# A change to a kernel

A Trainium2 kernel in raw Bass. Each change is traced through the code before it is run; then its result is given, and at the end why.

## The inputs

From the reference program:

~~~python
kernel_name = 'mk_xattn_seq_d2_seqx_r4_294ca2'
~~~

The reference program's inputs, by name, type and shape:

~~~text
x: float32 [16, 112, 320]
ctx_768: float32 [16, 375, 192]
L0_xattn_Wq: float32 [320, 320]
L0_xattn_Wk: float32 [192, 320]
L0_xattn_Wv: float32 [192, 320]
L0_xattn_Wq_ca: float32 [4, 320]
L0_xattn_Wk_ca: float32 [192, 320]
L0_xattn_Wv_ca: float32 [192, 320]
L0_xattn_Wout: float32 [320, 320]
L0_xattn_b_out: float32 [320]
L1_xattn_Wq: float32 [320, 320]
L1_xattn_Wk: float32 [192, 320]
L1_xattn_Wv: float32 [192, 320]
L1_xattn_Wo: float32 [320, 320]
L1_xattn_bo: float32 [320]
~~~

## The kernel

This version passes the check below. Parts that the changes do not touch are left out, as marked.

~~~python
from contextlib import ExitStack
import concourse.bass as bass
from concourse import mybir
F32 = mybir.dt.float32
F32R = mybir.dt.float32r
ALU = mybir.AluOpType
ACT = mybir.ActivationFunctionType
AX = mybir.AxisListType.X
B, SQ, HID = 16, 112, 320
SK, CAD, NTOK = 375, 192, 4
SKE = SK - NTOK
SKP = SK + 1
H0, D0 = 8, 40
H1, D1 = 20, 16
KC, NKC = 125, 3
P = 128
# ... lines 17 to 24 left out
C_WO0 = C_WO1 + 3 * HID
C_ALL = C_WO0 + 3 * HID
SLOTS, LAG, GROUP = 7, 2, 4
# ... lines 28 to 52 stand in the diff
    for i in range(SLOTS):
        if i < SLOT_L1 and t < B:
            SCORED[t, i] = (0, t, i)
        elif i >= SLOT_L1 and t >= 1:
            SCORED[t, i] = (1, t - 1, i - SLOT_L1)
GROUPS = list(SCORED.values())
NUMBER = {g: n for n, g in enumerate(GROUPS)}
def filled(name, b):
    return AT[name, b] + 1
def bank(name, b):
    return AT[name, b] % 2
def drained(name, b):
    return AT[name, b] // 2 + 1
def scored_at(t, i, before=0):
    n = SLOTS * t + i - before
    return SCORED.get((n // SLOTS, n % SLOTS))
# ... lines 69 to 81 stand in the diff
        def sb(name, shape, dt=F32):
            return ctx.enter_context(nc.sbuf_tensor(name, shape, dt))
        def sem(name):
            return ctx.enter_context(nc.semaphore(name))
# ... lines 86 to 88 left out
        stage = sb("stage", [P, 4, NKC, SKP])
        PT = arena[:, 0:2688].rearrange("p (s k n) -> p s k n", s=2, k=NKC)
# ... lines 91 to 94 left out
        k0_stack = sb("k0_stack", [P, H0, SKP], F32R)
        k1_stack = [sb(f"k1_stack{i}", [P, H1 // 2, SKP], F32R) for i in range(2)]
        v0 = sb("v0", [P, NKC, H0 * 64])
        v1 = [sb(f"v1_{i}", [P, NKC, H1 * 32]) for i in range(2)]
        ctx_raw = sb("ctx_raw", [P, 2, SKP])
        ctx_hi = [sb(f"ctx_hi{i}", [P, 2, SKP], F32R) for i in range(2)]
        ctx_lo = [sb(f"ctx_lo{i}", [P, SKP], F32R) for i in range(2)]
        x_raw = sb("x_raw", [P, 3, SQ])
        x_hi = sb("x_hi", [P, 3, SQ], F32R)
# ... lines 104 to 110 stand in the diff
        o0T = sb("o0T", [P, 4, SQ])
        o1T = sb("o1T", [P, G1, SQ])
        hn0 = sb("hn0", [SQ, HID])
        hn1 = sb("hn1", [SQ, HID])
        x1 = sb("x1", [SQ, HID])
        x1b = [sb(f"x1b{i}", [SQ, HID]) for i in range(2)]
# ... lines 117 to 120 left out
        gst = sb("gst", [96, HID], F32R)
# ... lines 122 to 131 left out
        negmax = sb("negmax", [SQ, 2, GROUP])
# ... lines 133 to 140 left out
        p3T = sb("p3T", [96, SQ], F32R)
# ... lines 142 to 149 left out
        g_hi, g_lo = (v1[i][:, 0:2, :].rearrange("p k n -> p (k n)").rearrange("p (m n) -> p m n", m=4)
# ... lines 151 to 164 left out
        bankS = ctx.enter_context(nc.psum_tensor("bankS", [P, 2, 512], F32))
        bankST = ctx.enter_context(nc.psum_tensor("bankST", [P, NKC, 512], F32))
        bankO = ctx.enter_context(nc.psum_tensor("bankO", [P, 512], F32))
        bankX = [ctx.enter_context(nc.psum_tensor(f"bankX{i}", [P, 512], F32)) for i in range(2)]
        bank_mT = bankO[0:GROUP, 0:SQ]
        gq_banks = [bankST[:, 2, :], bankO[:, :], bankS[:, 0, :], bankS[:, 1, :]]
        g_banks = [bankST[:, 0, :], bankST[:, 1, :], bankST[:, 2, :], bankO[:, :]]
# ... lines 172 to 174 left out
        bd_loaded = sem("bd_loaded")
        bias_loaded = sem("bias_loaded")
        const_loaded = sem("const_loaded")
# ... lines 178 to 183 stand in the diff
        gq_done = sem("gq_done")
        gq_drained = sem("gq_drained")
        g_done = sem("g_done")
        g_rounded = sem("g_rounded")
        g_split = sem("g_split")
        g_stored = sem("g_stored")
        g_loaded = sem("g_loaded")
# ... lines 191 to 198 left out
        max_done = sem("max_done")
        mT_done = sem("mT_done")
        mT_copied = sem("mT_copied")
# ... lines 202 to 208 stand in the diff
        unit_filled = sem("unit_filled")
        bank_drained = [sem(f"bank_drained{i}") for i in range(2)]
        k1_rounded = sem("k1_rounded")
# ... lines 212 to 218 left out
        x_split = sem("x_split")
        ctx_split = sem("ctx_split")
# ... lines 221 to 233 left out
        out_stored = [sem(f"out_stored{i}") for i in range(2)]
# ... lines 235 to 247 left out
        def _(sp):
# ... lines 249 to 254 left out
            def load_x(b):
                if b > 0:
                    sp.wait_ge(x_split, b)
                    sp.wait_ge(ca_split, b)
                    sp.wait_ge(unit_filled, filled("W2", b - 1))
                sp.dma_start(x_raw[:, :, :].rearrange("p c q -> p (c q)").unsqueeze(1), xT_cols[:, b:b + 1, :])\
                    .then_inc(x_loaded, 16)
                sp.dma_start(ca_raw[:, :].unsqueeze(1), caS_cols[:, b:b + 1, :]).then_inc(ca_loaded, 16)
            def load_ctx(b):
                if b > 0:
                    sp.wait_ge(ctx_split, b)
                sp.dma_start(ctx_raw[:, :, :].rearrange("p c n -> p (c n)").unsqueeze(1), ctx_cols[:, b:b + 1, :])\
                    .then_inc(ctx_loaded, 16)
            def load_xp(b):
                if b > 0:
                    sp.wait_ge(xb_ready, b)
                    sp.wait_ge(unit_filled, filled("PV2", b - 1))
                sp.dma_start(xp[:, :].unsqueeze(1), xp_cols[:, b:b + 1, :]).then_inc(xp_loaded, 16)
            def stack_k0(b, rs):
                if b == 0:
                    sp.wait_ge(zeroed, 4)
                else:
                    sp.wait_ge(st_done, NUMBER[0, b - 1, 1] + 1)
                sp.wait_ge(bank_drained[bank("K0_2", b)], drained("K0_2", b))
                for r in rs:
                    nch = 3 if r < 2 else 2
                    for part, src in enumerate((k0_lo, k0_hi, k0_hi)):
                        to = D0 * part
                        sp.dma_start(k0_stack[to:to + D0, r:r + 3 * (nch - 1) + 1:3, :].bitcast(F32),
                                     src[D0 * r:D0 * r + D0, 0:nch, :]).then_inc(k0_stacked, 16)
            def stack_k1(b, rs):
                if b == 0:
                    sp.wait_ge(zeroed, 4)
                elif b >= 2:
                    sp.wait_ge(st_done, NUMBER[1, b - 2, G1 - 1] + 1)
                sp.wait_ge(bank_drained[bank("K1_2", b)], drained("K1_2", b))
                for r in rs:
                    for dst, src in k1_moves(b, r):
                        sp.dma_start(dst, src).then_inc(k1_stacked[b % 2], 16)
            sp.dma_start(cst[:, :], consts).then_inc(const_loaded, 16)
            sp.dma_start(bd[:, :, :], bd96).then_inc(bd_loaded, 16)
# ... lines 296 to 299 left out
            sp.dma_start(caT_sb[:, :, :], caT).then_inc(w_ca_loaded, 16)
            sp.dma_start(wca, w_ca).then_inc(w_ca_loaded, 16)
            load_xp(0)
            load_weights(4)
            load_weights(3)
            sp.wait_ge(w_split, 2)
            sp.dma_start(wqT_sb, wqT).then_inc(w_qT_loaded, 16)
            load_weights(2)
            sp.dma_start(bias_sb[:, :, :], bias).then_inc(bias_loaded, 16)
# ... lines 309 to 341 stand in the diff
        def _(pool):
            def rounded(hi, src):
                rows, cols = src.shape
                return nc.gpsimd.tensor_tensor(hi, src, one[0:rows, :].broadcast_to((rows, cols)), ALU.mult)
            def split_ca(b):
                pool.wait_ge(ca_loaded, 16 * (b + 1))
                if b > 0:
                    pool.wait_ge(unit_filled, filled("S2_1", b - 1))
                rounded(ca_st[:, :], ca_raw[:, :]).then_inc(pool_chain, 1)
                pool.wait_ge(pool_chain, 5 * b + 1)
                nc.gpsimd.tensor_tensor(ca_st[32:64, :], ca_raw[32:64, :], ca_st[32:64, :].bitcast(F32),
                                        ALU.subtract).then_inc(ca_split, 1)
            def split_x(b):
                pool.wait_ge(x_loaded, 16 * (b + 1))
                pool.wait_ge(ca_split, b + 1)
                if b > 0:
                    pool.wait_ge(unit_filled, filled("q0", b - 1))
                rounded(x_hi[:, :, :].rearrange("p c q -> p (c q)"),
                        x_raw[:, :, :].rearrange("p c q -> p (c q)")).then_inc(pool_chain, 1)
                pool.wait_ge(pool_chain, 5 * b + 2)
                nc.gpsimd.tensor_tensor(x_lo[:, :, :], x_raw[:, 0:2, :], x_hi[:, 0:2, :].bitcast(F32),
                                        ALU.subtract).then_inc(pool_chain, 1)
                pool.wait_ge(pool_chain, 5 * b + 3)
                nc.gpsimd.tensor_tensor(x_hi[64:128, 2, :], x_raw[64:128, 2, :],
                                        x_hi[64:128, 2, :].bitcast(F32), ALU.subtract).then_inc(x_split, 1)
# ... lines 367 to 388 left out
            def normalise2(b):
                pool.wait_ge(rsum2_done, b + 1)
                pool.wait_ge(w2_expanded if b == 0 else ctx_split, b + 1)
                nc.gpsimd.tensor_tensor(prob2[0:SQ], prob2[0:SQ],
                                        rsum2[:, :].unsqueeze(2).broadcast_to((SQ, H0, SQ)),
                                        ALU.mult).then_inc(prob2_ready, 1)
# ... lines 395 to 410 left out
            def stack_k1(b, rs):
                if b >= 2:
                    pool.wait_ge(st_done, NUMBER[1, b - 2, G1 - 1] + 1)
                pool.wait_ge(bank_drained[bank("K1_2", b)], drained("K1_2", b))
                for r in rs:
                    for dst, src in k1_moves(b, r):
                        pool.dma_start(dst, src).then_inc(k1_stacked_pool[b % 2], 16)
            nc.gpsimd.memset(qn[:, :].bitcast(F32), 0.0).then_inc(zeroed, 1)
            pool.wait_ge(const_loaded, 16)
            split_ca(0)
            split_x(0)
            split_ctx(0)
            expand_w2(0)
            for tile in (k0_stack, *k1_stack):
# ... lines 425 to 448 stand in the diff
                        nc.gpsimd.memset(v1[i][:, :, :].rearrange("p k (h d) -> p k h d", d=32)[:, :, :, D1:D1 + 1],
# ... lines 450 to 455 stand in the diff
                if t + 2 < B:
                    split_ca(t + 2)
                    split_x(t + 2)
        @block.scalar
        def _(act):
            def round_weights(i):
                act.wait_ge(w_loaded[i], 16)
                nc.scalar.activation(weight_part(i, WH), raw_weights[i], ACT.Copy).then_inc(w_rounded, 1)
# ... lines 464 to 469 left out
            def exps(g):
                layer, b, k = g
                n = NUMBER[g]
                dst = PT[:, n % 2]
                act.wait_ge(st_done, n + 1)
                if n >= 2:
                    act.wait_ge(pv_done, n - 1)
                if layer == 0:
                    nc.scalar.activation(dst[0:KC, 0:2, :], bankST[0:KC, 0:2, 0:GROUP * SQ], ACT.Exp)
                    nc.scalar.activation(dst[0:KC - NTOK, 2, :], bankST[0:KC - NTOK, 2, 0:GROUP * SQ], ACT.Exp)\
                        .then_inc(exp_done, 1)
                else:
                    nc.scalar.activation(dst[0:KC], bankST[0:KC, :, 0:GROUP * SQ], ACT.Exp).then_inc(exp_done, 1)
            def place_m(g):
                layer, b, k = g
                n = NUMBER[g]
                src = mT[:, n % MT_BUFS, :].bitcast(F32)
# ... lines 487 to 496 stand in the diff
                for h in range(4 * half, 4 * half + 4):
                    last = nc.scalar.activation(prob2[0:SQ, h, :], X[0:SQ, (h % 4) * SQ:(h % 4 + 1) * SQ], ACT.Exp,
                                                bias=negmax2[:, h:h + 1], accum_out=sum2[:, h:h + 1])
                last.then_inc(bank_drained[bank(f"S2_{half}", b)], 1)
            def unit(name, b):
                X = bankX[bank(name, b)]
                free = bank_drained[bank(name, b)]
# ... lines 504 to 510 left out
                if kind == "S3":
                    act.wait_ge(bank_drained[bank("S3", b)], drained("S3", b))
# ... lines 513 to 544 left out
                elif kind == "q0":
                    if b == 0:
                        act.wait_ge(zeroed, 1)
                    dst = qn[:, 0:H0 * 120].rearrange("p (h a d) -> p h a d", h=H0, a=3)[:, :, 0:3:2, :]
                    src = X[0:SQ, 0:HID].rearrange("p (h d) -> p h d", h=H0).unsqueeze(2)
                    nc.scalar.activation(dst, src.broadcast_to((SQ, H0, 2, D0)), ACT.Copy, scale=SCALE0)\
                        .then_inc(q0_rounded, 1)
                elif kind == "q1":
                    dst = qn[:, :].rearrange("p (h a d) -> p h a d", h=H1, a=4)[:, :, 0:3:2, :]
                    src = X[0:SQ, 0:HID].rearrange("p (h d) -> p h d", h=H1).unsqueeze(2)
                    nc.scalar.activation(dst, src.broadcast_to((SQ, H1, 2, D1)), ACT.Copy, scale=SCALE1)\
                        .then_inc(q1_rounded, 1)
                elif kind == "q0T":
                    if b >= 1:
                        act.wait_ge(st_done, NUMBER[0, b - 1, i] + 1)
                    nc.scalar.activation(q0T[0:M_ROW0, 4 * i:4 * i + 4, :].rearrange("p h q -> p (h q)"),
# ... lines 561 to 570 stand in the diff
                    nc.scalar.activation(w2s[:, :], X[0:96, 0:SQ], ACT.Copy, scale=SCALE0).then_inc(w2_rounded, 1)
                elif kind == "T2":
                    nc.scalar.activation(prob2T[0:SQ, 4 * i:4 * i + 4, :].rearrange("p h q -> p (h q)"),
                                         X[0:SQ, 0:4 * SQ], ACT.Copy).then_inc(free, 1)
                elif kind == "PV2":
                    nc.scalar.activation(hs1T.rearrange("p c q -> p (c q)"), X[:, 0:4 * SQ], ACT.Copy)\
                        .then_inc(free, 1)
                elif kind in ("hn0T", "hn1T", "x1T"):
                    nc.scalar.activation(act_hi[:, 0:2, :].rearrange("p c q -> p (c q)"), X[:, 0:2 * SQ], ACT.Copy)
                    nc.scalar.activation(act_hi[0:64, 2, :], X[0:64, 2 * SQ:3 * SQ], ACT.Copy)\
                        .then_inc(t_rounded, 1)
                elif kind == "p3T":
                    nc.scalar.activation(p3T[:, :], X[0:96, 0:SQ], ACT.Copy).then_inc(free, 1)
            def round_p3(b):
                act.wait_ge(p3_ready, b + 1)
                src = p3[:, :, :].rearrange("p h n -> p (h n)").unsqueeze(1)
                nc.scalar.activation(p3w[:, 0:3:2, :].bitcast(F32R), src.broadcast_to((SQ, 2, H0 * NTOK)), ACT.Copy)\
                    .then_inc(p3_rounded, 1)
# ... lines 589 to 591 left out
            unit("q0", 0)
            for i in range(3):
                unit(f"K0_{i}", 0)
            exps2(0, 0)
            exps2(0, 1)
            unit("q0T_0", 0)
            unit("q0T_1", 0)
            round_weights(2)
# ... lines 600 to 625 stand in the diff
                dve.wait_ge(w_rounded, {0: 1, 1: 2, 2: 3, 3: 4, 4: 5}[i])
                nc.vector.tensor_tensor(weight_part(i, WL), raw_weights[i], weight_part(i, WH).bitcast(F32),
                                        ALU.subtract).then_inc(w_split, 1)
            def drain_token_products():
                for n, dst in enumerate((k2bd, v2bd)):
                    dve.wait_ge(token_done, n + 1)
                    for c in range(3):
                        rows = P if c < 2 else 64
                        src = bankST[0:rows, n, c * 64:c * 64 + 64]
                        mask = mask3[0:rows, c, :]
                        if n == 0:
                            last = nc.vector.tensor_tensor(
# ... lines 638 to 640 left out
                        else:
                            last = nc.vector.tensor_tensor(
# ... lines 643 to 646 left out
                    last.then_inc(token_drained, 1)
            def drain_query_keys(m):
                dve.wait_ge(gq_done, m + 1)
                nc.vector.tensor_scalar(gq[:, m, :].rearrange("p (b h k) -> p h b k", b=B, h=H0),
                                        gq_banks[m].rearrange("p (h b k) -> p h b k", h=H0, b=B), SCALE0, None,
                                        ALU.mult).then_inc(gq_drained, 1)
            def split_g(m):
# ... lines 654 to 656 left out
                nc.vector.tensor_tensor(g_lo[:, m, :].bitcast(F32R), g_banks[m][:, 0:HID], g_hi[:, m, :],
                                        ALU.subtract).then_inc(g_split, 1)
            def scaled_lo(dst, src, scale, hi):
                return nc.vector.scalar_tensor_tensor(out=dst, in0=src, scalar=scale, in1=hi, op0=ALU.mult,
                                                      op1=ALU.subtract)
            def maximum(g, pair):
# ... lines 663 to 671 stand in the diff
                dve.wait_ge(mT_done, n + 1)
                nc.vector.tensor_copy(mT[:, n % MT_BUFS, :], bank_mT).then_inc(mT_copied, 1)
            def copy_o(g):
                layer, b, k = g
                n = NUMBER[g]
                dve.wait_ge(pv_done, n + 1)
                if layer == 0:
                    dst, src = o0T[:, 2 * k:2 * k + 2, :].rearrange("p c q -> p (c q)"), bankO[:, 0:2 * SQ]
                else:
                    at = (2 + n % 2) * SQ
                    dst, src = o1T[:, k, :], bankO[:, at:at + SQ]
                nc.vector.tensor_copy(dst, src).then_inc(o_copied, 1)
            def normalised(name, b, dst, X, heads, width, d, rec, ready):
                dve.wait_ge(unit_filled, filled(name, b))
                src = X[0:SQ, 0:heads * width].rearrange("p (h w) -> p h w", h=heads)
                nc.vector.reciprocal(rec.unsqueeze(2), src[:, :, d:d + 1]).then_inc(rec_done, 1)
# ... lines 688 to 691 left out
            def unit(name, b):
                X = bankX[bank(name, b)]
                free = bank_drained[bank(name, b)]
                kind, _, i = name.partition("_")
                i = int(i or 0)
                if kind == "K1":
                    dve.wait_ge(k1_rounded, 3 * b + i + 1)
                    rows = P if i < 2 else 64
                    nc.vector.tensor_tensor(k1_lo[0:rows, i, :].bitcast(F32R), X[0:rows, 0:SKP],
                                            k1_hi[0:rows, i, :], ALU.subtract).then_inc(free, 1)
                elif kind == "K0":
                    dve.wait_ge(k0_rounded, 3 * b + i + 1)
                    rows = 120 if i < 2 else 80
                    nc.vector.tensor_tensor(k0_lo[0:rows, i, :].bitcast(F32R), X[0:rows, 0:SKP],
                                            k0_hi[0:rows, i, :], ALU.subtract).then_inc(free, 1)
                elif kind == "q0":
                    dve.wait_ge(q0_rounded, b + 1)
                    parts = qn[:, 0:H0 * 120].rearrange("p (h a d) -> p h a d", h=H0, a=3)
                    scaled_lo(parts[:, :, 1, :], X[0:SQ, 0:HID].rearrange("p (h d) -> p h d", h=H0), SCALE0,
                              parts[:, :, 0, :].bitcast(F32)).then_inc(free, 1)
                elif kind == "q1":
                    dve.wait_ge(q1_rounded, b + 1)
# ... lines 714 to 719 stand in the diff
                elif kind == "S2":
                    dve.wait_ge(unit_filled, filled(name, b))
                    nc.vector.tensor_reduce(negmax2[:, 4 * i:4 * i + 4],
                                            X[0:SQ, 0:4 * SQ].rearrange("p (h k) -> p h k", h=4), axis=AX,
                                            op=ALU.max, negate=True).then_inc(max2_done, 1)
                elif kind == "S3":
                    dve.wait_ge(unit_filled, filled(name, b))
                    sc = X[0:SQ, 0:H0 * NTOK].rearrange("p (h k) -> p h k", h=H0)
                    nc.vector.tensor_reduce(negmax3[:, :], sc, axis=AX, op=ALU.max, negate=True)\
                        .then_inc(p3_vec, 1)
                    dve.wait_ge(p3_vec, 3 * b + 1)
                    nc.vector.tensor_tensor(p3[:, :, :], sc,
                                            negmax3[:, :].unsqueeze(2).broadcast_to((SQ, H0, NTOK)), ALU.add)\
                        .then_inc(free, 1)
# ... lines 734 to 757 left out
            def reciprocal2(b):
                dve.wait_ge(bank_drained[bank("S2_0", b)], drained("S2_0", b))
                dve.wait_ge(bank_drained[bank("S2_1", b)], drained("S2_1", b))
                nc.vector.reciprocal(rsum2[:, :], sum2[:, :]).then_inc(rsum2_done, 1)
            def normalise3(b):
                dve.wait_ge(exp3_done, b + 1)
                nc.vector.reduce_sum(sum3[:, :], p3[:, :, :], axis=AX).then_inc(p3_vec, 1)
                dve.wait_ge(p3_vec, 3 * b + 2)
                nc.vector.reciprocal(rsum3[:, :], sum3[:, :]).then_inc(p3_vec, 1)
                dve.wait_ge(p3_vec, 3 * b + 3)
                nc.vector.tensor_tensor(p3[:, :, :], p3[:, :, :],
                                        rsum3[:, :].unsqueeze(2).broadcast_to((SQ, H0, NTOK)), ALU.mult)\
                    .then_inc(p3_ready, 1)
            def split_p3(b):
                dve.wait_ge(p3_rounded, b + 1)
                nc.vector.tensor_tensor(p3w[:, 1, :].bitcast(F32R), p3[:, :, :].rearrange("p h n -> p (h n)"),
                                        p3w[:, 0, :], ALU.subtract).then_inc(p3_split, 1)
# ... lines 775 to 778 left out
            unit("q0", 0)
            for i in range(3):
                unit(f"K0_{i}", 0)
            unit("S2_0", 0)
            unit("S2_1", 0)
            drain_token_products()
            reciprocal2(0)
            for m in range(4):
                drain_query_keys(m)
# ... lines 788 to 818 stand in the diff
            def token_products():
                pe.wait_ge(w_ca_loaded, 32)
                for n in range(2):
                    for c in range(3):
                        m = P if c < 2 else 64
                        for a in range(2):
                            k = P if a == 0 else 64
                            last = nc.tensor.matmul(bankST[0:m, n, c * 64:c * 64 + 64],
                                                    wca[0:k, a, n * HID + c * P:n * HID + c * P + m],
                                                    caT_sb[0:k, a, :], start=(a == 0), stop=(a == 1))
                    last.then_inc(token_done, 1)
            spans = [(0, 0, 4, True, False), (1, 3, 4, False, True), (1, 4, 7, True, False), (2, 6, 7, False, True),
                     (2, 7, 8, True, True)]
            def query_keys(m):
# ... lines 833 to 835 left out
                for c, h0, h1, start, stop in spans:
                    k = P if c < 2 else 64
                    cols = slice(h0 * B * NTOK, h1 * B * NTOK)
                    last = nc.tensor.matmul(gq_banks[m][:, cols], wqT_sb[0:k, c, m * P:m * P + P], k2bd[0:k, c, cols],
                                            start=start, stop=stop)
                last.then_inc(gq_done, 1)
            def out_values(m):
# ... lines 843 to 847 left out
                for c in range(3):
                    k = P if c < 2 else 64
                    last = nc.tensor.matmul(g_banks[m][:, 0:HID], v2bd[0:k, c, m * P:m * P + P], wo0_raw[0:k, c, :],
                                            start=(c == 0), stop=(c == 2))
                last.then_inc(g_done, 1)
            def in_parts(dst, passes):
                for n, (lhs, rhs) in enumerate(passes):
                    last = nc.tensor.matmul(dst, lhs, rhs, start=(n == 0), stop=(n == len(passes) - 1))
                return last
            def unit(name, b):
                X = bankX[bank(name, b)]
                kind, _, i = name.partition("_")
                i = int(i or 0)
                if AT[name, b] >= 2:
                    pe.wait_ge(bank_drained[bank(name, b)], drained(name, b) - 1)
                if kind in ("K0", "K1"):
                    hi, lo = ctx_hi[b % 2], ctx_lo[b % 2]
                    if kind == "K0" and i == 0:
                        pe.wait_ge(ctx_split, b + 1)
                        if b == 0:
                            pe.wait_ge(w_split, 2)
# ... lines 869 to 871 left out
                    a, c = slice(at, at + m), slice(KV_COLS + at, KV_COLS + at + m)
                    last = in_parts(X[0:m, 0:SKP], [
                        (WH[:, a], hi[:, 0, :]), (WH[:, a], lo[:, :]), (WL[:, a], hi[:, 0, :]),
                        (WH[:, c], hi[:, 1, :]), (WL[:, c], hi[:, 1, :])])
                elif kind in ("V0", "V1"):
# ... lines 877 to 882 left out
                    last = in_parts(X[0:KC, 0:HID], [
# ... lines 884 to 963 left out
                elif kind == "T2":
                    if i == 0:
                        pe.wait_ge(prob2_ready, b + 1)
                    for h in range(4):
                        last = nc.tensor.transpose(X[0:SQ, h * SQ:h * SQ + SQ], prob2[0:SQ, 4 * i + h, :],
                                                   ident[0:SQ, 0:SQ])
                elif kind == "PV2":
# ... lines 971 to 973 left out
                    for h in range(H0):
                        last = nc.tensor.matmul(X[64 * (h % 2):64 * (h % 2) + 64, (h // 2) * SQ:(h // 2 + 1) * SQ],
                                                xp[:, 64 * h:64 * h + 64], prob2T[0:SQ, h, :],
                                                start=True, stop=True)
                elif kind == "S3":
# ... lines 979 to 981 left out
                    for c in range(4):
                        last = nc.tensor.matmul(X[0:SQ, 0:32], hs1T[:, c, :], gq[:, c, 32 * b:32 * b + 32],
                                                start=(c == 0), stop=(c == 3))
                last.then_inc(unit_filled, 1)
            def scores(g, pair):
                layer, b, k = g
                n = NUMBER[g]
                if n > 0 or pair > 0:
                    pe.wait_ge(max_done, 2 * n + pair)
                else:
                    pe.wait_ge(gq_drained, 4)
                if pair == 0 and layer == 0:
                    if k == 0:
                        pe.wait_ge(k0_stacked, 16 * DMAS_K0 * (b + 1))
                    pe.wait_ge(bank_drained[bank(f"q0T_{k}", b)], drained(f"q0T_{k}", b))
                if pair == 0 and layer == 1:
# ... lines 998 to 1000 left out
                    pe.wait_ge(bank_drained[bank(f"q1T_{k // 2}", b)], drained(f"q1T_{k // 2}", b))
                for j in range(2):
                    h = GROUP * k + 2 * pair + j
                    if layer == 0:
# ... lines 1005 to 1013 stand in the diff
                pe.wait_ge(max_done, 2 * n + 2)
                if n > 0:
                    pe.wait_ge(mT_copied, n)
                else:
                    pe.wait_ge(g_split, 4)
                if attended > 0:
                    pe.wait_ge(o_copied, attended)
                nc.tensor.transpose(bank_mT, negmax[:, n % 2, :], ident[0:SQ, 0:SQ]).then_inc(mT_done, 1)
            def shifted_scores(g):
                layer, b, k = g
                n = NUMBER[g]
                if layer == 0:
                    pe.wait_ge(m0_placed, 16 * (G0 * b + k + 1))
                else:
                    pe.wait_ge(m1_placed, 16 * (G1 * b + k + 1))
                if n > 0:
                    pe.wait_ge(exp_done, n)
                if layer == 0:
# ... lines 1032 to 1056 stand in the diff
                n = NUMBER[g]
                pe.wait_ge(exp_done, n + 1)
                pe.wait_ge(mT_copied, transposed)
                if n > 0:
                    pe.wait_ge(o_copied, n)
                if k == 0:
                    for i in range(NKC):
                        pe.wait_ge(bank_drained[bank(f"V{layer}_{i}", b)], drained(f"V{layer}_{i}", b))
                src = PT[:, n % 2]
# ... lines 1066 to 1069 left out
                for c, j in at_once:
                    h = GROUP * k + j
                    if layer == 0:
                        keys = KC if c < 2 else KC - NTOK
                        dst = bankO[64 * (j % 2):64 * (j % 2) + 64, (j // 2) * SQ:(j // 2 + 1) * SQ]
                        v = v0[0:keys, c, 64 * h:64 * h + 64]
                    else:
                        keys = KC
# ... lines 1078 to 1085 stand in the diff
                unit(name, 0)
            token_products()
            unit("q0T_0", 0)
            unit("q0T_1", 0)
            for m in range(4):
# ... lines 1091 to 1098 stand in the diff
                unit(f"V0_{i}", 0)
            attended = transposed = 0
            for t in ITERATIONS:
                for i in range(SLOTS):
# ... lines 1103 to 1121 stand in the diff
    import numpy as np
    import concourse.bacc as bacc
    from concourse.bass_utils import run_bass_kernel_spmd
    f = np.float32
    def rows3(w):
        return np.stack([w[..., 0:128, :], w[..., 128:256, :],
                         np.concatenate([w[..., 256:320, :]] * 2, axis=-2)], axis=-2)
# ... lines 1129 to 1147 left out
    first, rest = np.arange(128), np.tile(np.arange(128, 192), 2)
# ... lines 1149 to 1182 left out
~~~

## The check

Each version is built for the chip and then run in the instruction-level simulator with its race detector on. The run must end, and the outputs must be finite and agree with the reference within bounds. A version can fail by a data race, a semaphore race, a deadlock, NaN or inf, wrong values, a read of memory that it has not written, or a refusal by the build. The simulator fills memory that was never written with NaN and refuses most reads of bytes that still belong to an earlier tile.

## Change 1, to the kernel above

~~~diff
--- before.py
+++ after.py
@@ -28,25 +28,27 @@
 G0, G1 = H0 // GROUP, H1 // GROUP
 SLOT_L1 = 2
 M_ROW0, M_ROW1 = 3 * D0, 3 * D1
+ROWS1 = 64 + 3 * D1
 DMAS_K0, DMAS_K1 = 9, 12
 MT_BUFS = 4
 UNITS = [
-    ([("W2", 1), ("V1_0", -1)], [("q1T_0", -1), ("V1_1", -1), ("q1T_1", -1)]),
-    ([("V1_2", -1), ("q1T_2", -1), ("K1_0", 0)], [("N1a", -2), ("q0", 1), ("p3T", 0)]),
-    ([("K1_1", 0), ("N1b", -2), ("S2_0", 1)], [("hn1T", -2), ("K1_2", 0), ("S2_1", 1)]),
-    ([("K0_0", 1), ("q0T_0", 1)], [("K0_1", 1), ("out1", -2)]),
-    ([("N0", 0), ("K0_2", 1), ("q0T_1", 1)], [("hn0T", 0), ("T2_0", 1), ("V0_0", 1)]),
-    ([("T2_1", 1), ("out0", 0), ("V0_1", 1)], [("x1T", 0), ("PV2", 1)]),
-    ([("q1", 0), ("S3", 1)], [("V0_2", 1)]),
+    ([("V1_0", -1)], [("q1T_0", -1)], [("V1_1", -1)], [("W2", 1), ("PV2", 0)]),
+    ([("q1T_1", -1), ("V1_2", -1)], [("q1T_2", -1)], [("q0", 1)], [("N1a", -2), ("K1_0", 0)]),
+    ([("K1_1", 0)], [("S3", 0)], [("N1b", -2), ("S2_0", 1)], [("K1_2", 0)]),
+    ([("S2_1", 1)], [("K0_0", 1)], [("hn1T", -2), ("q0T_0", 1)], [("K0_1", 1)]),
+    ([("K0_2", 1)], [("N0", 0), ("p3T", 0)], [("out1", -2)], [("q0T_1", 1)]),
+    ([("hn0T", 0)], [("V0_0", 1)], [("out0", 0)], [("T2_0", 1)]),
+    ([("x1T", 0)], [("V0_1", 1), ("T2_1", 1)], [("q1", 0)], [("V0_2", 1)]),
 ]
-FIRST_UNITS = ["W2", "q0", "K0_0", "K0_1", "K0_2", "S2_0", "S2_1", "q0T_0", "q0T_1", "T2_0", "T2_1", "PV2", "S3",
+PHASES = range(4)
+FIRST_UNITS = ["W2", "q0", "K0_0", "K0_1", "K0_2", "S2_0", "S2_1", "q0T_0", "q0T_1", "T2_0", "T2_1",
                "V0_0", "V0_1", "V0_2"]
 ITERATIONS = range(0, B + 2)
 def units_of(t, i, phase):
     return [(name, t + off) for name, off in UNITS[i][phase]
             if 0 <= t + off < B and not (off == 1 and t < 0)]
 ORDER = [(name, 0) for name in FIRST_UNITS] + [
-    u for t in ITERATIONS for i in range(SLOTS) for phase in (0, 1) for u in units_of(t, i, phase)]
+    u for t in ITERATIONS for i in range(SLOTS) for phase in PHASES for u in units_of(t, i, phase)]
 AT = {u: n for n, u in enumerate(ORDER)}
 SCORED = {}
 for t in range(B + 1):
@@ -69,13 +71,6 @@
 def heads_of(g):
     layer, _, k = g
     return range(GROUP * k, GROUP * k + GROUP)
-def m_column(layer, j):
-    return j if layer == 0 else 2 * (j % 2) + j // 2
-def st_place(layer, j, c):
-    if layer == 0:
-        return c, SQ * j
-    odd, pair = j % 2, j // 2
-    return (odd, SQ * (2 * c + pair)) if c < 2 else (2, SQ * (2 * odd + pair))
 def xattn_kernel(nc, xT, xpad, ctxT, caS, caT, w_all, w_ca, wqT, bd96, consts, bias, out):
     g_rows = nc.dram_tensor("g_rows", [B, 3, 32, HID], F32, kind="Internal").ap()
     with ExitStack() as ctx:
@@ -104,7 +99,8 @@
         x_lo = sb("x_lo", [P, 2, SQ], F32R)
         qn = sb("qn", [SQ, H1 * 64], F32R)
         q0T = sb("q0T", [P, H0, SQ], F32R)
-        q1T = [sb(f"q1T{i}", [P, H1 // 2, SQ], F32R) for i in range(2)]
+        q1T = sb("q1T", [P, H1 // 2, 2, SQ], F32R)
+        odd_rows = sb("odd_rows", [P, 1])
         xp = sb("xp", [SQ, H0 * 64])
         act_hi = sb("act_hi", [P, 3, SQ], F32R)
         act_lo = sb("act_lo", [P, 2, SQ], F32R)
@@ -178,6 +174,9 @@
         w_rounded = sem("w_rounded")
         w_split = sem("w_split")
         zeroed = sem("zeroed")
+        q1T_zeroed = sem("q1T_zeroed")
+        q1T_cleared = sem("q1T_cleared")
+        q1T_rounded = sem("q1T_rounded")
         v_cleared = sem("v_cleared")
         token_done = sem("token_done")
         token_drained = sem("token_drained")
@@ -202,7 +201,6 @@
         m0_placed = sem("m0_placed")
         m1_placed = sem("m1_placed")
         st_done = sem("st_done")
-        even_done = sem("even_done")
         exp_done = sem("exp_done")
         pv_done = sem("pv_done")
         o_copied = sem("o_copied")
@@ -309,33 +307,30 @@
             load_ctx(1)
             load_x(1)
             stack_k0(0, range(3))
+            for m in range(4):
+                sp.wait_ge(g_split, m + 1)
+                for part, src in enumerate((g_lo, g_hi, g_hi)):
+                    sp.dma_start(g_rows[4 * m:4 * m + 4, part], src[:, m, :]).then_inc(g_stored, 16)
             for t in ITERATIONS:
-                for i in range(SLOTS):
-                    if i == 0 and t + 1 < B:
-                        load_xp(t + 1)
-                    if i == 2 and t + 2 < B:
-                        load_x(t + 2)
-                        load_ctx(t + 2)
-                    if i == 3 and t < B:
-                        if t > 0:
-                            sp.wait_ge(unit_filled, filled("out0", t - 1))
-                        else:
-                            sp.wait_ge(g_stored, 16 * 12)
-                        sp.dma_start(gst[:, :].bitcast(F32), g_rows[t].rearrange("a r n -> (a r) n"))\
-                            .then_inc(g_loaded, 16)
-                    if i == 3 and t < B:
-                        stack_k1(t, (0, 1))
-                    if i == 4 and t < B:
-                        stack_k1(t, (2,))
-                    if i == 5 and t + 1 < B:
-                        stack_k0(t + 1, (0, 1))
-                    if i == 6 and t + 1 < B:
-                        stack_k0(t + 1, (2,))
-                    if i == 6 and t < B:
-                        stack_k1(t, (3,))
-                    if i == 4 and 0 <= t - 2:
-                        sp.wait_ge(bank_drained[bank("out1", t - 2)], drained("out1", t - 2))
-                        sp.dma_start(out[t - 2], x1b[t % 2][:, :]).then_inc(out_stored[t % 2], 16)
+                if t < B:
+                    if t > 0:
+                        sp.wait_ge(unit_filled, filled("out0", t - 1))
+                    else:
+                        sp.wait_ge(g_stored, 16 * 12)
+                    sp.dma_start(gst[:, :].bitcast(F32), g_rows[t].rearrange("a r n -> (a r) n"))\
+                        .then_inc(g_loaded, 16)
+                if t + 1 < B:
+                    load_xp(t + 1)
+                if t + 2 < B:
+                    load_x(t + 2)
+                    load_ctx(t + 2)
+                if t < B:
+                    stack_k1(t, range(4))
+                if t + 1 < B:
+                    stack_k0(t + 1, range(3))
+                if 0 <= t - 2:
+                    sp.wait_ge(bank_drained[bank("out1", t - 2)], drained("out1", t - 2))
+                    sp.dma_start(out[t - 2], x1b[t % 2][:, :]).then_inc(out_stored[t % 2], 16)
             for i in range(2):
                 sp.wait_ge(out_stored[i], 16 * (B // 2))
         @block.gpsimd
@@ -425,24 +420,26 @@
                 nc.gpsimd.memset(tile[:, :, :].bitcast(F32), 1.0).then_inc(zeroed, 1)
             normalise2(0)
             add_bias0(0)
+            split_ca(1)
+            split_x(1)
+            pool.wait_ge(x_split, 2)
+            nc.gpsimd.memset(odd_rows[:, :], 1.0).then_inc(q1T_zeroed, 1)
+            pool.wait_ge(q1T_zeroed, 1)
+            nc.gpsimd.memset(odd_rows[0:64, :], 0.0).then_inc(q1T_zeroed, 1)
+            pool.wait_ge(q1T_zeroed, 2)
+            nc.gpsimd.memset(q1T[:, :, :, :].bitcast(F32), 0.0).then_inc(q1T_cleared, 1)
             pool.wait_ge(g_done, 4)
             nc.gpsimd.memset(v0[:, :, :], 0.0).then_inc(v_cleared, 1)
             pool.wait_ge(v_cleared, 1)
             nc.gpsimd.memset(v0[:, :, :].rearrange("p k (h d) -> p k h d", d=64)[:, :, :, D0:D0 + 1], 1.0)\
                 .then_inc(zeroed, 1)
-            for m in range(4):
-                pool.wait_ge(g_split, m + 1)
-                for part, src in enumerate((g_lo, g_hi, g_hi)):
-                    pool.dma_start(g_rows[4 * m:4 * m + 4, part], src[:, m, :]).then_inc(g_stored, 16)
-            split_ca(1)
-            split_x(1)
             for t in ITERATIONS:
                 if t + 1 < B:
                     expand_w2(t + 1)
                     split_ctx(t + 1)
-                    normalise2(t + 1)
                 if t == 0:
                     pool.wait_ge(g_stored, 16 * 12)
+                    pool.wait_ge(ctx_split, 2)
                     for i in range(2):
                         nc.gpsimd.memset(v1[i][:, :, :], 0.0).then_inc(v_cleared, 1)
                         pool.wait_ge(v_cleared, 2 + i)
@@ -450,6 +447,9 @@
                                          1.0).then_inc(zeroed, 1)
                 if t < B:
                     stack_k1(t, range(4, 8))
+                if t + 1 < B:
+                    normalise2(t + 1)
+                if t < B:
                     add_bias1(t)
                 if t + 1 < B:
                     add_bias0(t + 1)
@@ -487,10 +487,10 @@
                 act.wait_ge(mT_copied, n + 1)
                 if layer == 0:
                     act.dma_start(q0T[M_ROW0:M_ROW0 + 1, GROUP * k:GROUP * k + GROUP, :].bitcast(F32),
-                                 src.unsqueeze(1)).then_inc(m0_placed, 16)
+                                  src.unsqueeze(1)).then_inc(m0_placed, 16)
                 else:
-                    act.dma_start(q1T[b % 2][M_ROW1:M_ROW1 + 65:64, 2 * k:2 * k + 2, :].bitcast(F32),
-                                 src).then_inc(m1_placed, 16)
+                    act.dma_start(q1T[M_ROW1:M_ROW1 + 1, 2 * k:2 * k + 2, :, :].bitcast(F32),
+                                  src.unsqueeze(1)).then_inc(m1_placed, 16)
             def exps2(b, half):
                 act.wait_ge(max2_done, 2 * b + half + 1)
                 X = bankX[bank(f"S2_{half}", b)]
@@ -561,10 +561,13 @@
                                          X[0:M_ROW0, 0:4 * SQ], ACT.Copy).then_inc(free, 1)
                 elif kind == "q1T":
                     g = 4 if i < 2 else 2
-                    if b >= 2:
-                        act.wait_ge(st_done, NUMBER[1, b - 2, G1 - 1] + 1)
-                    nc.scalar.activation(q1T[b % 2][:, 4 * i:4 * i + g, :].rearrange("p h q -> p (h q)"),
-                                         X[:, 0:g * SQ], ACT.Copy).then_inc(free, 1)
+                    if b == 0:
+                        act.wait_ge(q1T_cleared, 1)
+                    else:
+                        act.wait_ge(st_done, NUMBER[1, b - 1, min(2 * i + 1, G1 - 1)] + 1)
+                    nc.scalar.activation(q1T[0:64, 4 * i:4 * i + g, 0, :],
+                                         X[0:64, 0:g * SQ].rearrange("p (h q) -> p h q", h=g), ACT.Copy)\
+                        .then_inc(q1T_rounded, 1)
                 elif kind == "W2":
                     if b >= 1:
                         act.wait_ge(w2_expanded, b)
@@ -600,26 +603,27 @@
             unit("T2_0", 0)
             unit("T2_1", 0)
             round_weights(3)
-            unit("PV2", 0)
             round_weights(4)
-            unit("S3", 0)
             for m in range(4):
                 round_g(m)
             for i in range(3):
                 unit(f"V0_{i}", 0)
-            round_p3(0)
             for t in ITERATIONS:
                 for i in range(SLOTS):
-                    if scored_at(t, i, LAG):
-                        exps(scored_at(t, i, LAG))
-                    if scored_at(t, i, 1):
-                        place_m(scored_at(t, i, 1))
+                    late, before = scored_at(t, i, LAG), scored_at(t, i, 1)
                     for u in units_of(t, i, 0):
                         unit(*u)
+                    if late:
+                        exps(late)
                     for u in units_of(t, i, 1):
                         unit(*u)
-                    if i == SLOTS - 1 and t + 1 < B:
-                        round_p3(t + 1)
+                    if before:
+                        place_m(before)
+                    if i == 3 and t < B:
+                        round_p3(t)
+                    for phase in (2, 3):
+                        for u in units_of(t, i, phase):
+                            unit(*u)
         @block.vector
         def _(dve):
             def split_weights(i):
@@ -663,9 +667,8 @@
                 layer, b, k = g
                 n = NUMBER[g]
                 keys = SKE if layer == 0 else SK
-                first, step = (2 * pair, 1) if layer == 0 else (pair, 2)
                 dve.wait_ge(scores_done, 2 * n + pair + 1)
-                nc.vector.tensor_reduce(negmax[:, n % 2, first:first + step + 1:step], bankS[0:SQ, :, 0:keys], axis=AX,
+                nc.vector.tensor_reduce(negmax[:, n % 2, 2 * pair:2 * pair + 2], bankS[0:SQ, :, 0:keys], axis=AX,
                                         op=ALU.max, negate=True).then_inc(max_done, 1)
             def copy_mT(g):
                 n = NUMBER[g]
@@ -714,6 +717,12 @@
                     parts = qn[:, :].rearrange("p (h a d) -> p h a d", h=H1, a=4)
                     scaled_lo(parts[:, :, 1, :], X[0:SQ, 0:HID].rearrange("p (h d) -> p h d", h=H1), SCALE1,
                               parts[:, :, 0, :].bitcast(F32)).then_inc(free, 1)
+                elif kind == "q1T":
+                    g = 4 if i < 2 else 2
+                    dve.wait_ge(q1T_rounded, 3 * b + i + 1)
+                    nc.vector.tensor_scalar(q1T[:, 4 * i:4 * i + g, 1, :],
+                                            X[:, 0:g * SQ].rearrange("p (h q) -> p h q", h=g), odd_rows[:, :], None,
+                                            ALU.mult).then_inc(free, 1)
                 elif kind == "W2":
                     dve.wait_ge(w2_rounded, b + 1)
                     scaled_lo(w2s[64:96, :], X[64:96, 0:SQ], SCALE0, w2s[64:96, :].bitcast(F32)).then_inc(free, 1)
@@ -788,31 +797,33 @@
             split_weights(2)
             split_weights(3)
             split_weights(4)
-            unit("S3", 0)
             for m in range(4):
                 split_g(m)
-            normalise3(0)
-            split_p3(0)
             for t in ITERATIONS:
                 for i in range(SLOTS):
                     g, before, late = scored_at(t, i), scored_at(t, i, 1), scored_at(t, i, LAG)
                     if g:
                         maximum(g, 0)
+                    for u in units_of(t, i, 0):
+                        unit(*u)
                     if before:
                         copy_mT(before)
-                    for u in units_of(t, i, 0):
+                    if i == 4 and t + 1 < B:
+                        reciprocal2(t + 1)
+                    for u in units_of(t, i, 1):
                         unit(*u)
                     if g:
                         maximum(g, 1)
+                    for u in units_of(t, i, 2):
+                        unit(*u)
                     if late:
                         copy_o(late)
-                    if i == 3 and t + 1 < B:
-                        reciprocal2(t + 1)
-                    for u in units_of(t, i, 1):
+                    for u in units_of(t, i, 3):
                         unit(*u)
-                    if i == SLOTS - 1 and t + 1 < B:
-                        normalise3(t + 1)
-                        split_p3(t + 1)
+                    if i == 2 and t < B:
+                        normalise3(t)
+                    if i == 3 and t < B:
+                        split_p3(t)
         @block.tensor
         def _(pe):
             pe.wait_ge(const_loaded, 16)
@@ -1005,9 +1016,8 @@
                         last = nc.tensor.matmul(bankS[0:SQ, j, 0:SKE + 1], q0T[0:M_ROW0, h, :],
                                                 k0_stack[0:M_ROW0, h, 0:SKE + 1], start=True, stop=True)
                     else:
-                        row = slice(64 * (h % 2), 64 * (h % 2) + M_ROW1)
-                        last = nc.tensor.matmul(bankS[0:SQ, j, 0:SKP], q1T[b % 2][row, h // 2, :],
-                                                k1_stack[b % 2][row, h // 2, :], start=True, stop=True)
+                        last = nc.tensor.matmul(bankS[0:SQ, j, 0:SKP], q1T[0:ROWS1, h // 2, h % 2, :],
+                                                k1_stack[b % 2][0:ROWS1, h // 2, :], start=True, stop=True)
                 last.then_inc(scores_done, 1)
             def transpose_m(g, attended):
                 n = NUMBER[g]
@@ -1032,25 +1042,16 @@
                     for j, h in enumerate(heads_of(g)):
                         for c in range(NKC):
                             keys = KC if c < 2 else KC - NTOK
-                            n_bank, col = st_place(layer, j, c)
-                            last = nc.tensor.matmul(bankST[0:keys, n_bank, col:col + SQ],
+                            last = nc.tensor.matmul(bankST[0:keys, c, SQ * j:SQ * j + SQ],
                                                     k0_stack[0:M_ROW0 + 1, h, KC * c:KC * c + keys],
                                                     q0T[0:M_ROW0 + 1, h, :], start=True, stop=True)
                 else:
-                    for even_c, odd_c in ((2, 0), (0, 1), (1, 2)):
-                        for pair in range(2):
-                            for odd, c in ((0, even_c), (1, odd_c)):
-                                if odd == 1 and c == 2 and pair == 0:
-                                    pe.wait_ge(even_done, G1 * b + k + 1)
-                                j = 2 * pair + odd
-                                h = GROUP * k + j
-                                row = slice(64 * odd, 64 * odd + M_ROW1 + 1)
-                                n_bank, col = st_place(layer, j, c)
-                                last = nc.tensor.matmul(bankST[0:KC, n_bank, col:col + SQ],
-                                                        k1_stack[b % 2][row, h // 2, KC * c:KC * c + KC],
-                                                        q1T[b % 2][row, h // 2, :], start=True, stop=True)
-                                if odd == 0 and c == 2 and pair == 1:
-                                    last.then_inc(even_done, 1)
+                    for pair in range(2):
+                        for c in range(NKC):
+                            last = nc.tensor.matmul(
+                                bankST[0:KC, c, 2 * SQ * pair:2 * SQ * pair + 2 * SQ],
+                                k1_stack[b % 2][0:ROWS1, 2 * k + pair, KC * c:KC * c + KC],
+                                q1T[0:ROWS1, 2 * k + pair, :, :].rearrange("p a q -> p (a q)"), start=True, stop=True)
                 last.then_inc(st_done, 1)
             def attend(g, transposed):
                 layer, b, k = g
@@ -1078,8 +1079,7 @@
                         at = (2 + n % 2) * SQ
                         dst = bankO[32 * j:32 * j + 32, at:at + SQ]
                         v = v1[b % 2][0:keys, c, 32 * h:32 * h + 32]
-                    n_bank, col = st_place(layer, j, c)
-                    last = nc.tensor.matmul(dst, v, src[0:keys, n_bank, col:col + SQ], start=(c == 0),
+                    last = nc.tensor.matmul(dst, v, src[0:keys, c, SQ * j:SQ * j + SQ], start=(c == 0),
                                             stop=(c == NKC - 1))
                 last.then_inc(pv_done, 1)
             for name in FIRST_UNITS[:7]:
@@ -1091,8 +1091,6 @@
                 query_keys(m)
             unit("T2_0", 0)
             unit("T2_1", 0)
-            unit("PV2", 0)
-            unit("S3", 0)
             for m in range(4):
                 out_values(m)
             for i in range(3):
@@ -1103,19 +1101,23 @@
                     g, before, late = scored_at(t, i), scored_at(t, i, 1), scored_at(t, i, LAG)
                     if g:
                         scores(g, 0)
+                    for u in units_of(t, i, 0):
+                        unit(*u)
                     if late:
                         shifted_scores(late)
                     if before:
-                        transpose_m(before, NUMBER[late] if late else attended)
+                        transpose_m(before, attended)
                         transposed = NUMBER[before] + 1
-                    for u in units_of(t, i, 0):
+                    for u in units_of(t, i, 1):
                         unit(*u)
                     if g:
                         scores(g, 1)
+                    for u in units_of(t, i, 2):
+                        unit(*u)
                     if late:
                         attend(late, transposed)
                         attended = NUMBER[late] + 1
-                    for u in units_of(t, i, 1):
+                    for u in units_of(t, i, 3):
                         unit(*u)
 def kernel(x, ctx_768, L0_xattn_Wq, L0_xattn_Wk, L0_xattn_Wv, L0_xattn_Wq_ca, L0_xattn_Wk_ca, L0_xattn_Wv_ca,
            L0_xattn_Wout, L0_xattn_b_out, L1_xattn_Wq, L1_xattn_Wk, L1_xattn_Wv, L1_xattn_Wo, L1_xattn_bo):
~~~

### Trace

1. Hunks in order.
   - Header: adds `ROWS1 = 64 + 48 = 112`. `UNITS` goes to four phases per slot. PV2 and S3 leave `FIRST_UNITS`, and their offset becomes 0.
   - `m_column` and `st_place` are removed.
   - q1T becomes one `[P, 10, 2, SQ]` tile, and `odd_rows` is added.
   - Semaphores: `q1T_zeroed`, `q1T_cleared` and `q1T_rounded` added, `even_done` removed.
   - SP: takes the g_rows stores and is reordered.
   - Pool: clears q1T, builds `odd_rows`, runs normalise2 later.
   - ACT: `place_m` writes row 48 only, and q1T is half written here.
   - DVE: negmax columns run in order, and DVE writes the odd half of q1T.
   - PE: layer 1 contracts 112 rows, and a shifted matmul covers two heads.

2. Space and names. Old q1T took 2·10·112·4 = 8960 bytes per partition, and the new one takes 10·2·112·4 = 8960. `odd_rows` adds 4 bytes before padding. No printed line still uses `even_done`, `st_place` or `m_column`.

3. Clearing q1T. Pool writes `odd_rows` to 1, waits `q1T_zeroed` 1, writes 0 to rows 0:64, waits 2, then clears q1T and increments `q1T_cleared`. ACT at b == 0 waits `q1T_cleared, 1`. DVE waits `q1T_rounded, 3 * b + i + 1`, which ACT posts after that wait. Both the read of `odd_rows` and the writes over the cleared bytes are therefore ordered.

4. Can q1T(b) be overwritten while b−1 is read? Unit i covers pairs 4i.., which are groups 2i and 2i+1. ACT waits `NUMBER[1, b - 1, min(2 * i + 1, G1 - 1)] + 1`, so groups 1, 3 and 4 for i = 0, 1, 2. DVE inherits this through `q1T_rounded`.
   Progress, with b = t−1. Group (1,t−2,1) is shifted at t−1 slot 5. Group 3 is shifted in t slot 0, and q1T_1 sits at slot 1 phase 0. Group 4 is shifted in t slot 1 ahead of phase 1, where q1T_2 sits. Each wait is met by PE work issued earlier.

5. Draining bankX for q1T. ACT reads the bank and posts `q1T_rounded`. DVE reads it next and posts `free`, once per unit. The two reads do not overlap, so there is no collision of two engines on one bank and quadrant, which the Trainium skill's PSUM page says raises an error even for read against read. `scores` waits for `free`, which covers both halves. The DVE instruction has one PSUM tensor and one SBUF [P,1] scalar, and is legal.

6. Which values now enter rows 0:112? Slot 1 (odd heads) has rows 0:64 equal to X·0 and rows 64:112 equal to q. Slot 0 (even heads) has rows 64:112 zero from the clear, since ACT writes only `q1T[0:64, ..., 0, :]`.
   Are rows 48:64 of slot 0 zero? q1 writes parts 0, 1 and 2 of each 64 columns. Part 3 was cleared once, but q0 writes all of `qn[:, 0:H0 * 120]`, columns 0:960. Heads 0 to 14 thus carry q0 leftovers in part 3, assuming the unprinted transposes take each pair's 128 columns. Even heads now contract them against k1_stack rows 48:64.

7. Does that change results? k1_stack was filled with 1.0. The stacked parts occupy three times 16 rows per half, if the unprinted `k1_moves` follows `M_ROW1 = 48`, leaving rows 48:64 at one. The leftovers then add a constant C per query and head, the same for every key. The maximum carries C as well. In the shifted pass, row 48 holds −max, so the exponent is s − max minus the leftover of row 48: again equal for all keys, and a single scaled q0 value. The softmax ratio cancels it, and the leftover is finite. The suspicion has substance but no numeric effect of size.

8. Row 48 and column order. negmax columns are 2·pair + j. The DMA destination is `q1T[48:49, 2k:2k+2, :, :]`, which walks head pair then parity, so mT row j lands at pair 2k + j//2, parity j%2. Both sides hold 4·112 elements. The row is written after `mT_copied`, hence after both score pairs. The next q1T unit rewrites row 48 in both slots (leftover or zero), and step 4 orders it.

9. Shifted matmul. The columns are 224·pair to 224·pair+224, ending at 448 ≤ 512. Column SQ·j matches `src[0:keys, c, SQ * j:...]` in `attend` and the PT width 2688/6 = 448. Every matmul starts and stops alone, so clearing written-bits harms nothing. All tiles begin at row 0, so removing `even_done` leaves no pair of row tiles to separate.

10. Four-phase order. PE runs scores 0, phase 0, shifted, transpose, phase 1, scores 1, phase 2, attend, phase 3. DVE and ACT keep the phases in the same relative order. ACT does exps after phase 0, and `place_m` after phase 1 waits for `copy_mT`, which DVE runs before phase 1. `transpose_m(before, attended)` uses the number reached by the previous attend, equal to `NUMBER[late]`. FIRST_UNITS now holds 14 names, and the printed PE calls follow them: seven, q0T, T2, V0.

11. PV2/S3 chain at t. PV2 is in slot 0, S3 in slot 2 phase 1, normalise3 at the end of slot 2, and round_p3 in slot 3 before split_p3. p3T is in slot 4 and out0 in slot 5. `p3_vec` still counts three per b, in order. split_p3(t) waits ACT's read of p3 before S3(t+1) overwrites it. The storage behind `hs1T` is in left-out lines and is not judged.

12. qn. q1T_2(t−1) is at slot 1 phase 1 and q0(t+1) at phase 2. ACT waits for q1T_2 to be filled before it issues q0, so the transposes have finished.

13. SP and Pool. Before the loop SP waits `g_split` 1 to 4, which PE, ACT and DVE produce without later SP work. `g_stored` 192 counts all 12 stores, and Pool's v1 clear waits on it.
    Trip t: gst waits out0(t−1). xp(t+1) waits PV2(t) at slot 0, x waits W2(t+1) at slot 0, k1 waits K1_2 at slot 2, k0 waits K0_2 at slot 4 and group (0,t,1) at slot 3. The output waits out1(t−2) at slot 4. The waits rise with program order. At t = 17 only the output remains.
    Pool's normalise2(t+1) needs reciprocal2 in slot 4, ahead of T2_0 in slot 5. `pool_chain` keeps its order ca, x, then ctx.

14. Weighing. The riskiest new access is the 112-row contraction over leftover rows 48:64. It is closed by the 1.0 fill of k1_stack, which makes the extra term the same for every key. q1T reuse is closed by the `st_done` wait and `q1T_rounded`. What remains open lies in unprinted aliases and waits. The forecast is a pass.

Verdict before the run: it passes the check (chance of passing: 75 in 100).

### Result

The version passed the check.

## Why change 1 passed

A near version failed with a data race:

~~~text
PsumBankConflict: PSUM bank conflict (core 0): DVE READ(bankX0) and the earlier Activation READ(bankX0) both use PSUM bank 6, partitions 0-31, and nothing orders them: the earlier instruction is Activation instruction #69 and engine DVE is only synchronized with Activation instructions through #67.
Prior Instruction I-1616 : ACT Activation wait:S[q1T_cleared]>=1 out=[dt.float32r@q1T_set:[[2240, 64], [224, 4], [1, 112]]] in=[dt.float32@bankX0_set:[[512, 64], [1, 448]], 0, 1, 0] func=ActivationFunctionType.Copy  update:S[bank_drained0]++1
[cut]
~~~

From that version to this one:

~~~diff
--- before.py
+++ after.py
@@ -42,5 +42,4 @@
 ]
 PHASES = range(4)
-DRAINS = {"q1T_0": 2, "q1T_1": 2, "q1T_2": 2}
 FIRST_UNITS = ["W2", "q0", "K0_0", "K0_1", "K0_2", "S2_0", "S2_1", "q0T_0", "q0T_1", "T2_0", "T2_1",
                "V0_0", "V0_1", "V0_2"]
@@ -52,8 +51,4 @@
     u for t in ITERATIONS for i in range(SLOTS) for phase in PHASES for u in units_of(t, i, phase)]
 AT = {u: n for n, u in enumerate(ORDER)}
-DRAINED, _sums = {}, [0, 0]
-for n, (name, b) in enumerate(ORDER):
-    _sums[n % 2] += DRAINS.get(name, 1)
-    DRAINED[name, b] = _sums[n % 2]
 SCORED = {}
 for t in range(B + 1):
@@ -70,5 +65,5 @@
     return AT[name, b] % 2
 def drained(name, b):
-    return DRAINED[name, b]
+    return AT[name, b] // 2 + 1
 def scored_at(t, i, before=0):
     n = SLOTS * t + i - before
@@ -182,4 +177,5 @@
         q1T_zeroed = sem("q1T_zeroed")
         q1T_cleared = sem("q1T_cleared")
+        q1T_rounded = sem("q1T_rounded")
         v_cleared = sem("v_cleared")
         token_done = sem("token_done")
@@ -572,5 +568,5 @@
                     nc.scalar.activation(q1T[0:64, 4 * i:4 * i + g, 0, :],
                                          X[0:64, 0:g * SQ].rearrange("p (h q) -> p h q", h=g), ACT.Copy)\
-                        .then_inc(free, 1)
+                        .then_inc(q1T_rounded, 1)
                 elif kind == "W2":
                     if b >= 1:
@@ -724,9 +720,5 @@
                 elif kind == "q1T":
                     g = 4 if i < 2 else 2
-                    dve.wait_ge(unit_filled, filled(name, b))
-                    if b == 0:
-                        dve.wait_ge(q1T_cleared, 1)
-                    else:
-                        dve.wait_ge(st_done, NUMBER[1, b - 1, min(2 * i + 1, G1 - 1)] + 1)
+                    dve.wait_ge(q1T_rounded, 3 * b + i + 1)
                     nc.vector.tensor_scalar(q1T[:, 4 * i:4 * i + g, 1, :],
                                             X[:, 0:g * SQ].rearrange("p (h q) -> p h q", h=g), odd_rows[:, :], None,
@@ -879,5 +871,5 @@
                 i = int(i or 0)
                 if AT[name, b] >= 2:
-                    pe.wait_ge(bank_drained[bank(name, b)], drained(name, b) - DRAINS.get(name, 1))
+                    pe.wait_ge(bank_drained[bank(name, b)], drained(name, b) - 1)
                 if kind in ("K0", "K1"):
                     hi, lo = ctx_hi[b % 2], ctx_lo[b % 2]
~~~

The change splits the draining of a layer-1 query bank between two engines. ACT reads `X[0:64, 0:g * SQ]` into slot 0 of `q1T`, and DVE reads `X[:, 0:g * SQ]` into slot 1. Both reads touch the same PSUM bank on partitions 0-63, so they need an order.

In the passing version ACT ends with `.then_inc(q1T_rounded, 1)` and DVE starts with `dve.wait_ge(q1T_rounded, 3 * b + i + 1)`. Only DVE posts `free`, so one count per unit means that both reads have finished, and `drained` can stay `AT[name, b] // 2 + 1`.

The near version let ACT post `free` itself, counted two drains through `DRAINS`, and had DVE wait only for `unit_filled` and `q1T_cleared` or `st_done`. Nothing ordered the two reads. The message names the pair: a DVE read of `bankX0` and ACT instruction I-1616, which waits on `q1T_cleared` and updates `bank_drained0`, both on bank 6, partitions 0-31.

The deciding rule is in the message and on the Trainium skill's PSUM page: two engines may not access one bank and quadrant at once, reads against reads included.

The 112-row contraction keeps its result because `k1_stack` is filled with 1.0, so leftovers in rows 48:64 shift every key alike, provided the unprinted `k1_moves` leaves those rows alone.

On a chip. No chip run of this version is shown, and a pass in the simulator leaves that open.

The trace in hindsight. Step 5 decided it: it names the two reads of one bank, the order through `q1T_rounded`, and the single `free`. The near version fails exactly where that order is missing. The recounts hold: 8960 bytes for both forms of `q1T`, 448 columns, `g_stored` 192, 14 first units. 

Steps 6 and 7 rest on the unprinted transposes and `k1_moves`; step 11 leaves the storage behind `hs1T` open. The pass settles these for the simulator only. Step 12 gives ACT's wait for q1T_2 as the order behind q0; the printed lines show ACT's program order, but not ACT's wait for q1T_2 to be filled, so that part too rests on left-out lines.

To carry over. When the draining of one PSUM bank is split between ACT and DVE, check that one read waits for the other's completion and that the bank is released only after both. Two reads in the same quadrant already conflict.
